# A change to a kernel

A Trainium2 kernel in raw Bass. Each change is traced through the code before it is run; then its result is given, and at the end why.

## The inputs

From the reference program:

~~~python
kernel_name = 'mk_sandwich_d1_jaxref_r8_2a0493'
~~~

The reference program's inputs, by name, type and shape:

~~~text
L0_attn_x: float32 [4, 512, 256]
L0_attn_Wq: float32 [2048, 256]
L0_attn_Wkv: float32 [256, 256]
L0_attn_Wkvh: float32 [32, 256]
L0_attn_Wg: float32 [32, 256]
L0_attn_Wout: float32 [256, 2048]
L0_ffn_router: float32 [256, 8]
L0_ffn_w_up_gate: float32 [8, 256, 352]
L0_ffn_w_down: float32 [8, 176, 256]
L0_ffn_shared_w_up_gate: float32 [256, 1408]
L0_ffn_shared_w_down: float32 [704, 256]
~~~

## The kernel

This version passes the check below. Parts that the changes do not touch are left out, as marked.

~~~python
from contextlib import ExitStack
import numpy as np
import concourse.bass as bass
from concourse import mybir
F32 = mybir.dt.float32
F32R = mybir.dt.float32r
BF16 = mybir.dt.bfloat16
U32 = mybir.dt.uint32
ALU = mybir.AluOpType
ACT = mybir.ActivationFunctionType
AX = mybir.AxisListType
P = 128
# ... lines 13 to 17 left out
S_BANKS = [[3], [2, 0], [1]]
# ... lines 19 to 23 left out
def decoder_layer(nc, x, wq, w0, wout, cos_t, sin_t, ident, causal, before, iota8,
                  router, w_up, w_dn, sw_up, sw_dn, out, dims):
    B, SEQ, H, D, E, NE, NS, CAP, HID, SHID = dims
# ... lines 27 to 29 left out
    EO = E // P
    UNITS = H * B
    H2 = HID - P
    UPW = 3 * P - (P - 64 - H2)
# ... lines 34 to 36 left out
    ST = CAP // P
    HC = CAP // 2
    SH = 3
    PART = [SH * P, NS * SHID - SH * P]
    SHW = [[min(P, w - i * P) for i in range(SH)] for w in PART]
    SHG = [[1 if 2 * w <= P else 2 for w in ws] for ws in SHW]
# ... lines 43 to 51 left out
    RUNS = shared_runs()
    RUNS_IN = [sum(1 for r in RUNS if r[3] <= part) for part in range(2)]
# ... lines 54 to 58 left out
    xg_dram = nc.dram_tensor("slot_inputs", [NE * CAP, E], F32).ap()
    yg_dram = nc.dram_tensor("slot_outputs", [NE * CAP, E], F32).ap()
    x_v = x.rearrange("(b t p) e -> b p t e", p=P, t=TPB)
    out_v = out.rearrange("(b t p) e -> b p t e", p=P, t=TPB)
    with ExitStack() as ctx:
        def sem(name):
            return ctx.enter_context(nc.semaphore(name))
        ps = [ctx.enter_context(nc.psum_tensor(f"ps{i}", [P, 512], F32)) for i in range(8)]
# ... lines 67 to 71 left out
        KB = 1024
        SLAB = 207 * KB
        ctx.enter_context(nc.sbuf_tensor("slab", [P, SLAB // 4], F32))
        def place(name, at, shape, dt=F32):
            return nc.alloc_sbuf_tensor_at(name, [P] + list(shape), dt, offset=slab0 + at)
        X_AT, XT_HI, XT_LO, Y_AT = 0, 16 * KB, 32 * KB, 48 * KB
        R1 = 64 * KB
        R2 = R1 + 40 * KB
        PT_AT = R2 + 72 * KB
        ROPE = PT_AT + 10 * KB
        SW0 = ROPE + 4 * KB
        small_at = [SW0 + EO * 2 * PART[0] * 4]
        def small(name, shape, dt=F32):
# ... lines 85 to 87 left out
            assert small_at[0] <= SLAB
# ... lines 89 to 102 left out
        wq_hi = place("wq_hi", R1, [H, EO, D], F32R)
        wq_lo = place("wq_lo", R1 + 16 * KB, [H, EO, D], F32R)
        wq_raw = place("wq_raw", R1 + 16 * KB, [H, EO * D])
        kt = place("kt", R1 + 32 * KB, [T])
        wo_hi = place("wo_hi", R2, [H, E], F32R)
        wo_lo = place("wo_lo", R2 + 16 * KB, [H, E], F32R)
        wo_raw = place("wo_raw", R2 + 16 * KB, [H, E])
        vp = place("vp", R2 + 32 * KB, [TILES, D])
        q_lo = place("q_lo", R2 + 40 * KB, [2, SEQ], F32R)
        k_lo = place("k_lo", R2 + 44 * KB, [2, SEQ], F32R)
        prob = place("prob", R2 + 48 * KB, [2, PACKED])
        inv_row = place("inv_row", R2 + 58 * KB, [2, SEQ])
        o_t = place("o_t", R2 + 62 * KB, [SEQ])
        o_hi = place("o_hi", R2 + 64 * KB, [2, SEQ], F32R)
        o_lo = place("o_lo", R2 + 68 * KB, [2, SEQ], F32R)
        pt = place("pt", PT_AT, [2, PACKED])
        rope_sb = place("rope_sb", ROPE, [2 * SEQ])
        cos_sb, sin_sb = rope_sb[:, 0:SEQ], rope_sb[:, SEQ:2 * SEQ]
        xn = place("xn", R1 + 8 * KB, [2, TPB, E])
        w0_hi = place("w0_hi", R2 + 2 * KB, [EO, 3 * P], F32R)
        w0_lo = place("w0_lo", R2 + 5 * KB, [EO, 3 * P], F32R)
        f_t, fcum_t, kvh_t, hc_t = (
            place(n, R2 + 8 * KB + k * 2 * KB, [SEQ])[:, :] for k, n in enumerate(("f_t", "fcum_t", "kvh_t", "hc_t")))
        ones_t = place("ones_t", SW0, [SEQ])[:, :]
        k_sw = place("k_sw", R2 + 42 * KB, [SEQ])
        k_cos = place("k_cos", R2 + 46 * KB, [SEQ])
        causal_f = place("causal_f", R2 + 66 * KB, [P])
        before_f = place("before_f", R2 + 66 * KB + 512, [P])
        w0_raw = place("w0_raw", R2 + 67 * KB, [EO, 3 * P])
        xn2 = place("xn2", R1, [TILES, E])
        GR = 20
        got = place("got", R1, [GR, E])
        after = [R1 + 20 * KB]
        def routing(name, shape, dt=F32):
            at = after[0]
            after[0] += int(np.prod(shape)) * 4
            assert after[0] <= R1 + 24 * KB
            return place(name, at, shape, dt)
        oh, pos_sb, pos_oh = routing("oh", [2, TILES, NE]), routing("pos_sb", [TILES, NE]), routing("pos_oh", [2, TILES, NE])
        slot, slot_in = routing("slot", [2, TILES]), routing("slot_in", [2, TILES])
        WN = max(2 * EO * UPW, EO * 2 * PART[0])
        assert 2 * WN * 4 <= 16 * KB
        w_hi = place("w_hi", R1 + 24 * KB, [WN], F32R)
        w_lo = place("w_lo", R1 + 24 * KB + WN * 4, [WN], F32R)
        def split_view(n, at=0):
            return [w[:, at:at + EO * n].rearrange("p (o n) -> p o n", o=EO) for w in (w_hi, w_lo)]
        sw_hl = [split_view(2 * w) for w in PART]
        up_hl = [split_view(UPW, r * EO * UPW) for r in range(2)]
# ... lines 151 to 156 stand in the diff
        dn_sb = place("dn_sb", at, [2, 2, E])
        at += 4 * E * 4
        sw_raw.append(place("sw_raw1", at, [EO, 2 * PART[1]])[:, :, :])
        at += EO * 2 * PART[1] * 4
# ... lines 161 to 167 stand in the diff
        at += SH * SEQ * 4
        yo = place("yo", at, [ST, E])[:, :, :]
        at += ST * E * 4
        LO = 64
        hid_hi, hid2_both, hid_lo = (place(n, at + k * CAP * 4, [CAP], F32R) for k, n in enumerate(("hid_hi", "hid2_both", "hid_lo")))
# ... lines 173 to 179 stand in the diff
        logit, top, top_f = (place(n, ROPE + 2 * KB + k * TILES * NE * 4, [TILES, NE]) for k, n in enumerate(("logit", "top", "top_f")))
        top_at = place("top_at", ROPE + 2 * KB + 3 * TILES * NE * 4, [TILES, NE], U32)
        out_shift = place("out_shift", ROPE, [TILES])
        id_f = small("id_f", [P])
        causal_row = small("causal_row", [SEQ])
        zeros = small("zeros", [E])
        vcol = small("vcol", [TPB, B * H])
        stats = small("stats", [TILES, 6])
        mv = small("mv", [TILES, 2])
# ... lines 189 to 197 left out
        iota_sb = small("iota_sb", [NE])
        group_w = [TPB * (B - 1), TPB]
        chosen, counts = ([small(f"{n}{g}", [NE, w], BF16) for g, w in enumerate(group_w)] for n in ("chosen", "counts"))
        same_expert = small("same_expert", [NE, group_w[0]], BF16)
        same_expert2 = small("same_expert2", [NE, group_w[1]], BF16)
# ... lines 203 to 230 left out
        pt_psum, pt_first_ready, pt_rest_ready = sem("pt_psum"), sem("pt_first_ready"), sem("pt_rest_ready")
        o_psum, o_ready, o_hi_ready, o_lo_ready = sem("o_psum"), sem("o_ready"), sem("o_hi_ready"), sem("o_lo_ready")
        proj_psum, y_taken = sem("proj_psum"), sem("y_taken")
        y_n_ready, x2_ready = sem("y_n_ready"), sem("x2_ready")
        xt2_psum, xt2_hi, xt2_lo = sem("xt2_psum"), sem("xt2_hi"), sem("xt2_lo")
        var2_ready, rstd2_ready, std2_ready, shift_ready = (
            sem("var2_ready"), sem("rstd2_ready"), sem("std2_ready"), sem("shift_ready"))
        xn2_ready, out_normed = sem("xn2_ready"), sem("out_normed")
        zeros_made, slots_cleared = sem("zeros_made"), sem("slots_cleared")
# ... lines 240 to 245 stand in the diff
        chosen_ready, pos_psum, pos_taken, slots_ready = (
            sem("chosen_ready"), sem("pos_psum"), sem("pos_taken"), sem("slots_ready"))
        scattered = sem("scattered")
        xg_in, up_in, dn_in = ([sem(f"{n}{r}") for r in range(2)] for n in ("xg_in", "up_in", "dn_in"))
        up_hi_ready, up_ready = sem("up_hi_ready"), sem("up_ready")
        xg_psum, xg_hi_ready, xg_ready = sem("xg_psum"), sem("xg_hi_ready"), sem("xg_ready")
        gu_psum, silu_ready, gu_free = sem("gu_psum"), sem("silu_ready"), sem("gu_free")
# ... lines 253 to 259 stand in the diff
        LAST_LN = [(b * TPB, (b + 1) * TPB) for b in range(B - 1)] + [(t, t + 2) for t in (TILES - 4, TILES - 2)]
        def tok(b):
            return slice(b * SEQ, (b + 1) * SEQ)
        def head(i):
            return i % H
        def batch(i):
            return i // H
        def back_step(b):
            return H * (b + 1) + 1
# ... lines 269 to 283 left out
        def xg_dst(buf, o):
            return buf[:, :, XG_W:CAP] if o is None else buf[:, o, 0:XG_W]
# ... lines 286 to 295 left out
        def group_tiles(g):
            return slice(GROUPS[g][0] * TPB, (GROUPS[g][-1] + 1) * TPB)
        def sw_cols(part, i):
            g, w = 2 * P * i, SHW[part][i]
            return ((g, g + w), (g + w, g + 2 * w)) if SHG[part][i] == 2 else ((g, g + 2 * w),)
        def sh_products(j, i, n):
            part = j // B
            return part * B * sum(SHG[0]) + j % B * sum(SHG[part]) + sum(SHG[part][:i]) + n
        def three_pass(pe, psum, w_hi, w_lo, m_hi, m_lo):
            for o in range(EO):
                for j, (w, m) in enumerate(((w_hi, m_hi), (w_hi, m_lo), (w_lo, m_hi))):
# ... lines 307 to 311 left out
        def _(sp):
# ... lines 313 to 348 left out
            def load_shared(part):
                for n, a, at, p_, a2, at2, w in RUNS:
                    if p_ == part:
                        wide, wide2 = min(P, SHID - a * P), SHW[part][a2]
# ... lines 353 to 379 left out
            for n, a, at, part, a2, at2, w in RUNS:
                sp.dma_start(sdn_sb[at2:at2 + w, part, a2, :], sw_dn[at:at + w, n, a, :]).then_inc(sdn_in, 16)
# ... lines 382 to 388 left out
            def load_slots(e, r):
                sp.dma_start(xg[:, r, :, :], xg_dram[bass.ds(e * CAP, CAP), :].rearrange("(p s) e -> p s e", p=P)) \
# ... lines 391 to 398 left out
            def expert_steps(e0, last):
                for r in range(2):
# ... lines 401 to 407 left out
                    sp.dma_start(yg_dram[bass.ds(e * CAP, CAP), :].rearrange("(p s) e -> p s e", p=P), yo) \
# ... lines 409 to 411 left out
            with sp.Fori(0, NE // 2 - 1) as pair:
                expert_steps(pair * 2, False)
            expert_steps(NE - 2, True)
# ... lines 415 to 423 left out
        def _(act):
# ... lines 425 to 440 left out
            def head_of(b):
                for o in range(EO):
                    act.wait_ge(xt_psum, b * EO + o + 1)
                    act.copy(xt_hi[:, o, tok(b)], ps[TURN_BANKS[b][o]][:]).then_inc(xt_hi_ready, 1)
            def gates_of(b):
                act.wait_ge(gate_psum, b + 1)
                rows, src = slice(2 * H * b, 2 * H * (b + 1)), ps[GATE_BANK[b]]
                if b:
                    act.copy(kvh_t[rows, :], src[0:2 * H, :])
# ... lines 450 to 456 left out
            def values_of(b):
                act.wait_ge(v_psum, b + 1)
                act.copy(vp[:, b * TPB:(b + 1) * TPB, :], ps[VALUE_BANK[b]][:]).then_inc(v_ready, 1)
            def head_of_wq(h0, h1):
                act.wait_ge(wq_in[h0 // WCH], 16)
                act.copy(wq_hi[:, h0:h1, :, :].rearrange("p h o d -> p (h o d)"),
                         wq_raw[:, h0:h1, :].rearrange("p h n -> p (h n)")).then_inc(wq_hi_ready, 1)
            def head_of_wo(h):
                act.wait_ge(wo_in[h // WCH], 16)
                act.copy(wo_hi[:, h, :], wo_raw[:, h, :]).then_inc(wo_hi_ready, 1)
            def swap_q(i):
# ... lines 468 to 470 left out
                act.copy(q_sw[0:64, :], ps_qo[64:128, :])
                act.copy(q_sw[64:128, :], ps_qo[0:64, :]).then_inc(q_swapped, 1)
            def exps(i, groups=range(3)):
                for k in groups:
                    tiles = S_BANKS[k]
# ... lines 476 to 478 left out
                    for nt in tiles:
# ... lines 480 to 491 left out
            def head_of_keys(i):
# ... lines 493 to 495 left out
                act.copy(k_hi[:, i % 2, :], kh_row[:, i % 2, :]).then_inc(kh_hi_ready, 1)
            def head_of_queries(i):
# ... lines 498 to 500 left out
                act.copy(q_hi[:, i % 2, :], q_sw[:]).then_inc(q_hi_ready, 1)
            def head_of_output(i):
# ... lines 503 to 505 left out
                act.copy(o_hi[:, i % 2, :], o_t[:]).then_inc(o_hi_ready, 1)
# ... lines 507 to 509 left out
                for t in range(TPB):
                    g = b * TPB + t
                    act.activation(xn2[:, g, :], x_sb[:, g, :], ACT.Identity, scale=rstd[:, g:g + 1],
                                   bias=shift[:, g:g + 1]).then_inc(xn2_ready, 1)
            def turned_head(b):
                for o in range(EO):
                    act.wait_ge(xt2_psum, b * EO + o + 1)
                    act.copy(xt_hi[:, o, tok(b)], ps[turn_bank(b, o)][:]).then_inc(xt2_hi, 1)
            def silus(j, tiles=range(SH)):
# ... lines 519 to 525 stand in the diff
                    ins = act.copy(logit_rows[32 * n:32 * (n + 1), :], ps[bank][0:32, :])
                ins.then_inc(logit_copied, 1)
            def factors_as_columns(k):
                act.wait_ge(vcol_psum, k + 1)
                if k:
                    src = ps[5][:].rearrange("p (m b c) -> p m b c", m=TPB, b=B)[:, :, 1:, H:]
                    act.copy(vcol[:, :, H:].rearrange("p m (b h) -> p m b h", b=B - 1), src).then_inc(vcol_ready, 1)
                else:
                    src = ps[3][:, 0:TPB * 2 * H].rearrange("p (m c) -> p m c", m=TPB)[:, :, H:]
                    act.copy(vcol[:, :, 0:H], src).then_inc(vcol_ready, 1)
            std_of_first()
            act.wait_ge(w0_in, 16)
            act.copy(w0_hi[:], w0_raw[:]).then_inc(w0_hi_ready, 1)
# ... lines 539 to 592 left out
                    head_of_wo(wo_head(i))
            turned_head(1)
            x_normed(2)
            turned_head(2)
            def first_sum(j):
                for half in range(2):
                    act.wait_ge(sy_psum, 2 * j + half + 1)
                    t = j * TPB + 2 * half
                    act.copy(y_sb[:, t:t + 2, :].rearrange("p t e -> p (t e)"), ps[6 + half][:]).then_inc(sy_taken, 1)
# ... lines 602 to 615 stand in the diff
            first_sum(3)
            def expert_head(e):
                for k, (bank, dst) in enumerate(XG_BANKS):
                    act.wait_ge(xg_psum, 3 * e + (k + 1))
                    act.copy(xg_dst(xg_hi, dst), xg_src(bank)).then_inc(xg_hi_ready, 1)
            def expert_steps(e0, last):
                for r in range(2):
                    e = e0 + r
                    for c in range(2):
# ... lines 625 to 633 left out
                    for k, (t0, n) in enumerate(YO_BANKS):
                        act.wait_ge(yo_psum, 3 * e + (k + 1))
                        act.copy(yo[:, t0:t0 + n, :], ps[6 + k % 2][:, 0:n * E]).then_inc(yo_ready, 1)
            def down_head(e, r):
                act.wait_ge(dn_in[r], 8 * (e - r) + 16)
                act.copy(dn_hi, dn_sb[:, r, 0, :])
                act.copy(dn2_both[0:LO, :], dn_sb[0:LO, r, 1, :])
                act.copy(dn2_both[LO:LO + H2, :], dn_sb[0:H2, r, 1, :]).then_inc(dn_hi_ready, 1)
            act.sem_inc(yo_ready, 3)
            expert_head(0)
# ... lines 644 to 653 stand in the diff
                for t in range(t0, t1):
                    act.activation(y_sb[:, t, :], y_sb[:, t, :], ACT.Identity, scale=rstd[:, t:t + 1],
                                   bias=out_shift[:, t:t + 1]).then_inc(out_normed, 1)
        @block.tensor
        def _(pe):
            pe.wait_ge(id_in, 16)
            def turn_x(b):
                pe.wait_ge(xn_ready, (b + 1) * TPB)
                if b == 2:
# ... lines 663 to 675 left out
            def gates(b):
# ... lines 677 to 680 left out
                project_rows(ps[GATE_BANK[b]][:], slice(2 * P, 3 * P), b).then_inc(gate_psum, 1)
            def keys(b):
                if b >= 2:
                    pe.wait_ge(v_ready, b)
                project_rows(ps[KEY_BANK[b]][:], slice(0, P), b).then_inc(k_psum, 1)
            def values(b):
                for t in range(TPB):
                    ts = slice(b * SEQ + t * P, b * SEQ + (t + 1) * P)
# ... lines 689 to 708 left out
            def scores(i, groups=range(3)):
# ... lines 710 to 712 left out
                for k in groups:
                    tiles = S_BANKS[k]
                    if i:
                        pe.wait_ge(exp_ready, 3 * (i - 1) + (k + 1))
                    for nt in tiles:
                        bank, at = s_slot(nt)
                        w = P * (nt + 1)
                        qs = slice(nt * P, (nt + 1) * P)
                        passes = ((q_rot, kh),) if i < PLAIN else ((q_hi, k_hi), (q_hi, k_lo), (q_lo, k_hi))
                        for j, (q_, k_) in enumerate(passes):
                            ins = pe.matmul(ps_s[bank][:, at:at + w], q_[:, r, qs], k_[:, r, 0:w],
                                            start=(nt == tiles[0] and j == 0),
                                            stop=(nt == tiles[-1] and j == len(passes) - 1))
# ... lines 726 to 744 left out
            def weigh_values(i):
# ... lines 746 to 751 left out
                for k, tiles in enumerate(PT_BANKS):
                    pe.wait_ge(pt_rest_ready, 2 * i + k) if k else pe.wait_ge(pt_first_ready, i + 1)
                    for mt in tiles:
                        cols = slice(COL_AT[mt], COL_AT[mt] + SEQ - mt * P)
# ... lines 756 to 758 left out
            def gather_output(i):
# ... lines 760 to 765 left out
                for j, (w, o_) in enumerate(((wo_hi, o_hi), (wo_lo, o_hi), (wo_hi, o_lo))):
# ... lines 767 to 784 left out
            def logits(g):
                for n, b in enumerate(GROUPS[g]):
# ... lines 787 to 797 left out
            def positions(g):
                pe.wait_ge(chosen_ready, g + 1)
                ts = group_tiles(g)
                dst = ps[TOKEN_BANK[g]][:, POS_AT:POS_AT + (ts.stop - ts.start) * NE]
# ... lines 802 to 852 left out
            def shared_up(j, tiles=range(SH)):
                c = j % B
                sw_hi, sw_lo = sw_hl[j // B]
                for i in tiles:
                    if j % B:
                        pe.wait_ge(s_hid_ready, (j - 1) * SH + i + 1)
                    for k, (a, z) in enumerate(sw_cols(j // B, i)):
                        three_pass(pe, ps[2 * i + k][0:z - a, :], lambda o: sw_hi[:, o, a:z], lambda o: sw_lo[:, o, a:z],
# ... lines 861 to 878 stand in the diff
            shared_up(0, [0])
            pe.wait_ge(logit_copied, 1)
            shared_up(0, [1])
            pe.wait_ge(y_taken, 2 * B)
            turn_logits(0)
            shared_up(0, range(2, SH))
# ... lines 885 to 891 stand in the diff
            shared_down(0)
            pe.wait_ge(sy_taken, 1)
            logits(1)
            shared_up(2, [0])
            pe.wait_ge(sy_taken, 2)
            turn_logits(1)
            shared_up(2, range(1, SH))
            positions(1)
# ... lines 900 to 912 left out
            def expert_up(e, r, c):
                m = 2 * e + c
                cs = slice(c * HC, (c + 1) * HC)
                w_hi_, w_lo_ = up_hl[r]
                for k, (a, z) in enumerate(((0, P), (P, 2 * P), (2 * P, UPW))):
# ... lines 918 to 923 left out
            def expert_down(e):
                pe.wait_ge(dn_ready, e + 1)
                for k, (t0, n) in enumerate(YO_BANKS):
# ... lines 927 to 929 left out
                    for q in range(n):
                        ts = slice((t0 + q) * P, (t0 + q + 1) * P)
# ... lines 932 to 949 left out
            pe.wait_ge(s_hid_ready, B * SH)
            turn_slots(0, 0)
            pe.wait_ge(sy_taken, 2 * B)
            with pe.Fori(0, NE // 2 - 1) as pair:
                expert_steps(pair * 2, False)
            expert_steps(NE - 2, True)
            pe.wait_ge(sw_split, 2)
            shared_up(B)
            pe.wait_ge(yo_ready, 3 * NE + 3)
# ... lines 959 to 963 left out
        def _(dve):
# ... lines 965 to 977 left out
            def stats_of_x(b):
                ts = slice(b * TPB, (b + 1) * TPB)
# ... lines 980 to 987 left out
                if b:
                    done(ins)
                    dve.tensor_scalar(neg_mean[:, ts], mv[:, ts, 0], -1.0, None, ALU.mult)
# ... lines 991 to 993 left out
            def normalize_first():
                dve.wait_ge(std_ready, 1)
                done(dve.reciprocal(rstd[:, 0:TPB], std[:, 0:TPB]))
                for t in range(TPB):
                    dve.tensor_scalar(xn[:, 0, t, :], x_sb[:, t, :], mv[:, t, 0:1], rstd[:, t:t + 1],
                                      ALU.subtract, ALU.mult).then_inc(xn_ready, 1)
            def rest_of(b):
                for o in range(EO):
                    dve.wait_ge(xt_hi_ready, b * EO + o + 1)
                    dve.tensor_tensor(xt_lo[:, o, tok(b)], ps[TURN_BANKS[b][o]][:],
                                      xt_hi[:, o, tok(b)].bitcast(F32), ALU.subtract).then_inc(xt_lo_ready, 1)
            def cos_of_keys(b):
# ... lines 1006 to 1008 left out
                dve.scalar_tensor_tensor(k_cos[:], ps[KEY_BANK[b]][:], -SCALE, cos_sb, ALU.mult, ALU.mult) \
# ... lines 1010 to 1015 left out
            def products_of_gates(k):
                n = 2 * H * B if k else 2 * H
                dve.memset(fcum_t[0:n, 0:1], 1.0)
                done(dve.tensor_tensor_scan(fcum_t[0:n, 1:SEQ], f_t[0:n, 0:SEQ - 1], ones_t[0:n, 0:SEQ - 1], 1.0,
                                            ALU.mult, ALU.mult))
            def scaled_gates(k):
                n = 2 * H * B if k else 2 * H
                done(dve.tensor_tensor(kvh_t[0:n, :], kvh_t[0:n, :] if k else ps[GATE_BANK[0]][0:n, :], fcum_t[0:n, :], ALU.mult))
            def sums_of_gates(k):
# ... lines 1025 to 1028 left out
                dve.tensor_tensor_scan(hc_t[0:n, :], ones_t[0:n, :], kvh_t[0:n, :], 0.0, ALU.mult, ALU.add).then_inc(hc_ready, 1)
            def cos_q(i):
                dve.wait_ge(q_swapped, i + 1)
                dve.tensor_tensor(q_cos[:], ps_qo[:], cos_sb, ALU.mult).then_inc(q_cos_ready, 1)
            def maxima(i, groups=range(3)):
                for k in groups:
                    dve.wait_ge(s_psum, 3 * i + (k + 1))
                    for nt in S_BANKS[k]:
                        bank, at = s_slot(nt)
                        s_ = ps_s[bank][:, at:at + P * (nt + 1)]
                        ins = dve.tensor_tensor_reduce(s_, s_, causal_row[:, (NT - 1 - nt) * P:], 1.0, BIG, ALU.add, ALU.min,
                                                       neg_max[:, i % 2, nt:nt + 1])
                    ins.then_inc(max_ready, 1)
            def rest_turned(i):
# ... lines 1043 to 1045 left out
                for k in (1, 2):
                    dve.wait_ge(pt_psum, 3 * i + (k + 1))
                    for mt in PT_BANKS[k]:
                        bank, at = pt_slot(mt)
                        w = SEQ - mt * P
                        ins = dve.tensor_scalar(pt[:, i % 2, COL_AT[mt]:COL_AT[mt] + w], ps_pt[bank][:, at:at + w],
                                                vcol[:, mt, col:col + 1], None, ALU.mult)
                    ins.then_inc(pt_rest_ready, 1)
            def rest_of_keys(i):
                dve.wait_ge(kh_hi_ready, i + 1 - PLAIN)
                dve.tensor_tensor(k_lo[:, i % 2, :], kh_row[:, i % 2, :], k_hi[:, i % 2, :].bitcast(F32), ALU.subtract) \
                    .then_inc(kh_ready, 1)
            def divide_output(i):
# ... lines 1059 to 1062 left out
                dve.tensor_tensor(o_t[:], ps_qo[:], inv_row[:, i % 2, :], ALU.mult).then_inc(o_ready, 1)
# ... lines 1064 to 1070 left out
            def rest_of_wo(h):
                dve.wait_ge(wo_hi_ready, h + 1)
                dve.tensor_tensor(wo_lo[:, h, :], wo_raw[:, h, :], wo_hi[:, h, :].bitcast(F32), ALU.subtract) \
                    .then_inc(wo_ready, 1)
            def take_back(b):
                dve.wait_ge(proj_psum, H * (b + 1))
                for half in range(2):
                    dve.tensor_copy(y_back[:, half, tok(b)], ps_acc[half][:]).then_inc(y_taken, 1)
# ... lines 1079 to 1093 left out
            def normalize_y(b, t):
                dve.wait_ge(rstd2_ready, 2 * b + 1)
                g = b * TPB + t
                dve.tensor_scalar(y_tile(b, t), y_tile(b, t), mv[:, g, 0:1], rstd[:, g:g + 1],
                                  ALU.subtract, ALU.mult).then_inc(y_n_ready, 1)
# ... lines 1099 to 1101 left out
            def shift_of(ts, shift):
                dve.scalar_tensor_tensor(shift[:, ts], mv[:, ts, 0], -1.0, rstd[:, ts], ALU.mult, ALU.mult) \
                    .then_inc(shift_ready, 1)
            def scale_x2(b):
                dve.wait_ge(rstd2_ready, 2 * b + 2)
                shift_of(slice(b * TPB, (b + 1) * TPB), shift)
            def rest_of_turned(b):
                for o in range(EO):
                    dve.wait_ge(xt2_hi, b * EO + o + 1)
                    dve.tensor_tensor(xt_lo[:, o, tok(b)], ps[turn_bank(b, o)][:], xt_hi[:, o, tok(b)].bitcast(F32),
                                      ALU.subtract).then_inc(xt2_lo, 1)
            def split_shared(n):
# ... lines 1114 to 1117 left out
                dve.tensor_tensor(sw_lo, sw_raw[n], sw_hi.bitcast(F32), ALU.subtract).then_inc(sw_split, 1)
            def first_scaled_keys(i):
                dve.wait_ge(kh_row_in[i], 16)
                dve.wait_ge(kt_ready, 1)
                dve.tensor_tensor(kh[:, i, :], kt[:, tok(0)], kh_row[:, i, :], ALU.mult).then_inc(kh_ready, 1)
# ... lines 1123 to 1194 left out
            def choose(g):
# ... lines 1196 to 1199 left out
                done(dve.tensor_copy(logit[:, ts, :].rearrange("p (b t) e -> p t b e", b=n), turned[:, :, :, 0:NE]))
# ... lines 1201 to 1206 left out
                ins = dve.tensor_tensor(gap[:, ts], top[:, ts, 1], top[:, ts, 0], ALU.subtract)
# ... lines 1208 to 1211 left out
                for k in range(2):
                    ins = dve.tensor_tensor(oh[:, k, ts, :], iota_sb[:].unsqueeze(1).to_broadcast([P, nt, NE]),
                                            top_f[:, ts, k:k + 1].to_broadcast([P, nt, NE]), ALU.is_equal)
                done(ins)
                done(dve.tensor_tensor(chosen[g][:].rearrange("p e t -> p t e"), oh[:, 0, ts, :], oh[:, 1, ts, :], ALU.add))
                ins = dve.tensor_tensor_scan(counts[g][:].rearrange("p e t -> p (e t)"),
                                             (same_expert, same_expert2)[g][:].rearrange("p e t -> p (e t)"),
                                             chosen[g][:].rearrange("p e t -> p (e t)"), 0.0, ALU.mult, ALU.add)
                if g:
                    done(ins)
                    last = group_w[g - 1] - 1
                    ins = dve.tensor_tensor(counts[g][:], counts[g][:],
                                            counts[g - 1][:, :, last:last + 1].to_broadcast([P, NE, nt]), ALU.add)
                ins.then_inc(chosen_ready, 1)
            def find_slots(g):
# ... lines 1227 to 1229 left out
                done(dve.tensor_copy(pos_sb[:, ts, :].rearrange("p t e -> p e t"),
                                     ps[TOKEN_BANK[g]][:, POS_AT:POS_AT + nt * NE].rearrange("p (e t) -> p e t", e=NE)))
                dve.sem_inc(pos_taken, 1)
                for k in range(2):
                    ins = dve.tensor_tensor(pos_oh[:, k, ts, :], oh[:, k, ts, :], pos_sb[:, ts, :], ALU.mult)
                done(ins)
                done(dve.tensor_reduce(pos[:, :, ts], pos_oh[:, :, ts, :], AX.X, ALU.add))
                expert_of = top_f[:, ts, 0:2].rearrange("p t k -> p k t")
                dve.scalar_tensor_tensor(slot[:, :, ts], expert_of, float(CAP), pos[:, :, ts], ALU.mult, ALU.add)
                done(dve.tensor_scalar(keep[:, :, ts], pos[:, :, ts], float(CAP), None, ALU.is_lt))
                done(dve.scalar_tensor_tensor(slot_in[:, :, ts], keep[:, :, ts], -SKIP, slot[:, :, ts],
                                              ALU.mult, ALU.add))
                dve.tensor_scalar(at_in[:, :, ts], slot_in[:, :, ts], SKIP, None, ALU.add).then_inc(slots_ready, 1)
# ... lines 1243 to 1255 stand in the diff
                    t = (j % B) * TPB + 2 * half
                    dst = y_sb[:, t:t + 2, :].rearrange("p t e -> p (t e)")
                    dve.tensor_tensor(dst, ps[6 + half][:], dst, ALU.add).then_inc(sy_taken, 1)
            rest_of_turned(1)
            rest_of_turned(2)
            take_back(B - 1)
            stats_of_y(B - 1)
            variances(B - 1)
            for t in range(TPB):
                normalize_y(B - 1, t)
            dve.wait_ge(y_n_ready, TPB * B)
            done(dve.tensor_tensor(x_sb[:, (B - 1) * TPB:, :].rearrange("p (o t) e -> p o (t e)", o=EO),
                                   x_sb[:, (B - 1) * TPB:, :].rearrange("p (o t) e -> p o (t e)", o=EO),
                                   y_back[:, :, tok(B - 1)], ALU.add))
# ... lines 1270 to 1287 stand in the diff
            done(dve.reciprocal(cw[:, 0, :], den[:]))
            done(dve.tensor_tensor(cw[:, 1, :], cw[:, 0, :], egap[:], ALU.mult))
            done(dve.tensor_tensor(cw[:], cw[:], keep[:], ALU.mult))
            def expert_rest(e):
                for k, (bank, o) in enumerate(XG_BANKS):
                    dve.wait_ge(xg_hi_ready, 3 * e + (k + 1))
                    dve.tensor_tensor(xg_dst(xg_lo, o), xg_src(bank), xg_dst(xg_hi, o).bitcast(F32),
                                      ALU.subtract).then_inc(xg_ready, 1)
            def expert_steps(e0, last):
                for r in range(2):
                    e = e0 + r
                    for c in range(2):
                        m = 2 * e + c
                        cs = slice(c * HC, (c + 1) * HC)
                        dve.wait_ge(silu_ready, 2 * m + 1)
                        dve.wait_ge(gu_psum, 3 * m + 2)
                        dve.tensor_tensor(hid[:, c, :], sg[:, c, :], ps[4][:, 0:HC], ALU.mult).then_inc(gu_free, 1)
# ... lines 1305 to 1307 left out
                        dve.tensor_tensor(hid_lo[:, cs], hid[:, c, :], hid_hi[:, cs].bitcast(F32),
                                          ALU.subtract).then_inc(hid_ready, 1)
                        dve.wait_ge(silu_ready, 2 * m + 2)
                        dve.tensor_tensor(hid2[0:H2, c, :], sg2[0:H2, c, :], ps[5][64:64 + H2, 0:HC],
                                          ALU.mult).then_inc(gu_free, 1)
# ... lines 1313 to 1315 left out
                        dve.tensor_tensor(hid2_both[LO:LO + H2, cs], hid2[0:H2, c, :],
                                          hid2_both[0:H2, cs].bitcast(F32), ALU.subtract).then_inc(hid_ready, 1)
# ... lines 1318 to 1320 left out
            dve.memset(dn2_lo[0:LO + H2, :].bitcast(F32), 0.0).then_inc(pad_ready, 1)
            dve.memset(hid2_both[32:LO, :].bitcast(F32), 0.0).then_inc(pad_ready, 1)
            dve.wait_ge(pad_ready, 2)
            expert_rest(0)
            with dve.Fori(0, NE // 2 - 1) as pair:
                expert_steps(pair * 2, False)
            expert_steps(NE - 2, True)
            split_shared(1)
            def routed_sum(pair):
# ... lines 1330 to 1336 stand in the diff
                                                 ALU.mult, ALU.add).then_inc(got_used, 1)
                dve.wait_ge(got_used, 4 * (pair + 1))
            def piece_stats(n):
                t0, t1 = LAST_LN[n]
                dve.wait_ge(sy_taken, 2 * B + t1 // 2)
                tile_stats(t0, t1, lambda t: y_sb[:, t, :])
                mean_and_var(t0, t1).then_inc(var2_ready, 1)
            def piece_scale(n):
                ts = slice(*LAST_LN[n])
# ... lines 1346 to 1348 left out
            shared_hidden(B)
            for b in range(B - 1):
                shared_hidden(B + b + 1)
                for half in range(2):
                    routed_sum(2 * b + half)
# ... lines 1354 to 1356 left out
            for half in range(2):
                routed_sum(2 * (B - 1) + half)
            for half in range(2):
                shared_sum(2 * B - 1, [half])
                piece_stats(B - 1 + half)
                piece_scale(B - 1 + half)
# ... lines 1363 to 1366 left out
        def _(pool):
# ... lines 1368 to 1370 left out
            pool.tensor_tensor(w0_lo[:], w0_raw[:], w0_hi[:].bitcast(F32), ALU.subtract).then_inc(w0_split, 1)
            def rest_of_wq(h0, h1):
                pool.wait_ge(wq_hi_ready, wq_part(h0) + 1)
                hs = slice(h0, h1)
                pool.tensor_tensor(wq_lo[:, hs, :, :].rearrange("p h o d -> p (h o d)"),
                                   wq_raw[:, hs, :].rearrange("p h n -> p (h n)"),
                                   wq_hi[:, hs, :, :].bitcast(F32).rearrange("p h o d -> p (h o d)"),
                                   ALU.subtract).then_inc(wq_ready, 1)
            def inverse_std(b):
                ts = slice(b * TPB, (b + 1) * TPB)
# ... lines 1381 to 1383 left out
                pool.tensor_tensor(shift[:, ts], neg_mean[:, ts], rstd[:, ts], ALU.mult).then_inc(xshift_ready, 1)
            def constants():
# ... lines 1386 to 1389 left out
                pool.tensor_tensor(rt_lo[:], rt_raw[:], rt_hi[:].bitcast(F32), ALU.subtract)
                pool.memset(causal_row[:, 0:SEQ - P], 0.0)
                pool.tensor_scalar(causal_row[:, SEQ - P:], causal_f[:], -1.0, None, ALU.mult).then_inc(consts_made, 1)
            def roped_keys(b):
                pool.wait_ge(k_swapped, b + 1)
                pool.tensor_tensor(k_sw[:], k_sw[:], sin_sb, ALU.mult).then_inc(k_sin_ready, 1)
# ... lines 1396 to 1398 left out
            def sin_q(i):
                pool.wait_ge(q_swapped, i + 1)
                pool.tensor_tensor(q_sw[:], q_sw[:], sin_sb, ALU.mult).then_inc(q_sin_ready, 1)
# ... lines 1402 to 1408 left out
            def rest_of_queries(i):
                pool.wait_ge(q_hi_ready, i + 1 - PLAIN)
                pool.tensor_tensor(q_lo[:, i % 2, :], q_sw[:], q_hi[:, i % 2, :].bitcast(F32), ALU.subtract) \
                    .then_inc(q_ready, 1)
            def scale_keys(i):
                pool.wait_ge(kh_row_in[i % 2], 16 * (i // 2 + 1))
                pool.tensor_tensor(kh_row[:, i % 2, :], kt[:, tok(batch(i))], kh_row[:, i % 2, :], ALU.mult) \
                    .then_inc(kh_scaled, 1)
            def rest_of_output(i):
                pool.wait_ge(o_hi_ready, i + 1)
                pool.tensor_tensor(o_lo[:, i % 2, :], o_t[:], o_hi[:, i % 2, :].bitcast(F32), ALU.subtract) \
                    .then_inc(o_lo_ready, 1)
            def add_y(b, half):
                pool.wait_ge(y_n_ready, TPB * b + 2 * half + 2)
                t0 = b * TPB + 2 * half
                xs = x_sb[:, t0:t0 + 2, :].rearrange("p t e -> p (t e)")
                pool.tensor_tensor(xs, xs, y_back[:, half, tok(b)], ALU.add).then_inc(x2_ready, 1)
            def inverse_std2(b, k):
                pool.wait_ge(var2_ready, 2 * b + k + 1)
                ts = slice(b * TPB, (b + 1) * TPB)
# ... lines 1429 to 1448 left out
            for i in range(UNITS):
# ... lines 1450 to 1455 left out
                for b in range(B - 1):
                    n = i - back_step(b)
                    if n == 2 or n == 9:
                        inverse_std2(b, n // 9)
                    if n == 5 or n == 7:
                        add_y(b, n // 7)
                if i + 3 < UNITS:
                    rest_of_queries(i + 3)
# ... lines 1464 to 1471 stand in the diff
                pool.wait_ge(slots_ready, g + 1)
                for t in range(ts.start, ts.stop):
                    for k in range(2):
                        pool.indirect_dma_start(
                            xg_dram[:, :], bass.IndirectOffsetOnAxis(ap=at_in[:, k, t:t + 1], axis=0), xn2[:, t, :],
                            None, bounds_check=NE * CAP - 1, oob_is_err=False).then_inc(scattered, 16)
            def split_up(e, r, first):
                hi, lo = up_hl[r]
# ... lines 1480 to 1484 left out
                pool.tensor_tensor(lo, up_raw[:, r, :, :], hi.bitcast(F32), ALU.subtract).then_inc(up_ready, 1)
            def rest_of_down(e, r):
                pool.wait_ge(dn_hi_ready, e + 1)
                pool.tensor_tensor(dn_lo, dn_sb[:, r, 0, :], dn_hi.bitcast(F32), ALU.subtract)
                pool.tensor_tensor(dn2_lo[0:H2, :], dn_sb[0:H2, r, 1, :], dn2_both[0:H2, :].bitcast(F32),
                                   ALU.subtract).then_inc(dn_ready, 1)
            pool.wait_ge(s_psum_g, sh_products(B, 0, 0))
            pool.wait_ge(pad_ready, 1)
            for e in range(NE + 1):
                if e < NE:
                    split_up(e, e % 2, e < 2)
                if e:
                    rest_of_down(e - 1, (e - 1) % 2)
            pool.wait_ge(scattered, 2 * TILES * 16)
            pool.wait_ge(rows_known, len(GROUPS))
            pool.wait_ge(yo_stored, 16 * NE + 16)
            for g in range(2 * TILES):
                k, t = g // 2 % 2, g // 4 * 2 + g % 2
                if g >= GR:
                    pool.wait_ge(got_used, g - GR + 1)
# ... lines 1505 to 1511 stand in the diff
def kernel(**inputs):
    import numpy as _np
    import concourse.bacc as _bacc
    from concourse import mybir as _mybir
    from concourse.bass_utils import run_bass_kernel_spmd as _run
    x, wq, wkv, wkvh, wg, wout, router, w_ug, w_dn, sw_ug, sw_dn = (_np.asarray(inputs[n]) for n in (
        "L0_attn_x", "L0_attn_Wq", "L0_attn_Wkv", "L0_attn_Wkvh", "L0_attn_Wg", "L0_attn_Wout", "L0_ffn_router",
        "L0_ffn_w_up_gate", "L0_ffn_w_down", "L0_ffn_shared_w_up_gate", "L0_ffn_shared_w_down"))
    B, SEQ, E = x.shape
    D = wkv.shape[0] // 2
    H = wq.shape[0] // D
    NE, HID = w_dn.shape[:2]
    J = sw_dn.shape[0]
    NS = 2
    EO = E // 128
    CAP = int(_np.ceil(B * SEQ * 2 / NE * 1.25))
# ... lines 1528 to 1530 left out
    ug = _np.zeros((NE, E, 2 * 128 + 64 + H2), x.dtype)
# ... lines 1532 to 1534 left out
    dn = _np.zeros((NE, 128, 2, E), x.dtype)
    dn[:, :, 0], dn[:, :H2, 1] = w_dn[:, :128], w_dn[:, 128:]
    tiles = [(i, min(128, SHID - i)) for i in range(0, SHID, 128)]
    sug = _np.stack([rows(_np.concatenate([sw_ug[:, q + n * SHID + i:q + n * SHID + i + w]
                                           for i, w in tiles for q in (0, J)], axis=1)) for n in range(NS)])
    sdn = _np.zeros((128, NS, len(tiles), E), x.dtype)
    for n in range(NS):
        for a, (i, w) in enumerate(tiles):
# ... lines 1543 to 1550 left out
    arrays = {
# ... lines 1552 to 1560 left out
        "iota8": _np.tile(_np.arange(NE, dtype=f32), (128, 1)),
        "router": rows(_np.concatenate([router, _np.zeros((E, 32 - NE), router.dtype)], axis=1)),
        "w_up": ug.reshape(NE, EO, 128, -1).transpose(0, 2, 1, 3),
# ... lines 1564 to 1571 left out
    decoder_layer(nc, *args, out, (B, SEQ, H, D, E, NE, NS, CAP, HID, SHID))
    r = _run(nc, [arrays], core_ids=[0])
    return r.results[0]["out_0_dram"].reshape(B, SEQ, E)
~~~

## The check

Each version is built for the chip and then run in the instruction-level simulator with its race detector on. The run must end, and the outputs must be finite and agree with the reference within bounds. A version can fail by a data race, a semaphore race, a deadlock, NaN or inf, wrong values, a read of memory that it has not written, or a refusal by the build. The simulator fills memory that was never written with NaN and refuses most reads of bytes that still belong to an earlier tile.

## Change 1, to the kernel above

~~~diff
--- before.py
+++ after.py
@@ -151,6 +151,7 @@
         sw_raw = [place("sw_raw0", SW0, [EO, 2 * PART[0]])[:, :, :]]
         at = R2
         sdn_sb = place("sdn_sb", at, [2, SH, E])
+        sdn_lo = place("sdn_lo", at, [2, SH, E], F32R)
         at += 2 * SH * E * 4
         up_raw = place("up_raw", at, [2, EO, UPW])
         at += 2 * EO * UPW * 4
@@ -161,7 +162,7 @@
         xg = place("xg", at, [2, ST, E])
         assert at + 2 * ST * E * 4 <= R2 + 32 * KB
         at = R2 + 32 * KB
-        s_hid = place("s_hid", at, [2, SH, SEQ])
+        s_hi = place("s_hi", at, [2, SH, SEQ], F32R)
         hid, hid2, sg, sg2 = (place(n, at + k * 2 * HC * 4, [2, HC]) for k, n in enumerate(("hid", "hid2", "sg", "sg2")))
         at += 2 * SH * SEQ * 4
         s_sg = place("s_sg", at, [SH, SEQ])
@@ -173,7 +174,10 @@
         at += 3 * CAP * 4
         dn_hi, dn2_both, dn_lo, dn2_lo = (place(n, at + k * E * 4, [E], F32R)[:, :]
                                           for k, n in enumerate(("dn_hi", "dn2_both", "dn_lo", "dn2_lo")))
-        assert at + 4 * E * 4 <= R2 + 72 * KB
+        at += 4 * E * 4
+        sdn_hi = [place("sdn_hi0", at, [SH, E], F32R), place("sdn_hi1", R1 + 24 * KB + 2 * WN * 4, [SH, E], F32R)]
+        assert at + SH * E * 4 <= R2 + 72 * KB and 2 * WN * 4 + SH * E * 4 <= 16 * KB
+        s_lo = place("s_lo", PT_AT, [SH, SEQ], F32R)
         xg_hi = place("xg_hi", PT_AT, [EO, CAP], F32R)
         xg_lo = place("xg_lo", PT_AT + 5 * KB, [EO, CAP], F32R)
         logit_rows = place("logit_rows", ROPE, [SEQ])
@@ -240,6 +244,8 @@
         sw_in, sdn_in, sw_split_hi, sw_split = sem("sw_in"), sem("sdn_in"), sem("sw_split_hi"), sem("sw_split")
         s_psum_g, s_silu, s_hid_ready, sy_psum, sy_taken = (
             sem("s_psum_g"), sem("s_silu"), sem("s_hid_ready"), sem("sy_psum"), sem("sy_taken"))
+        s_hi_ready, s_lo_ready, sdn_hi_ready, sdn_ready = (
+            sem("s_hi_ready"), sem("s_lo_ready"), sem("sdn_hi_ready"), sem("sdn_ready"))
         logit_psum, logit_copied, token_psum = (
             sem("logit_psum"), sem("logit_copied"), sem("token_psum"))
         gap_ready, egap_ready, rows_known = sem("gap_ready"), sem("egap_ready"), sem("rows_known")
@@ -253,7 +259,7 @@
         pad_ready, hid_hi_ready, hid_ready = sem("pad_ready"), sem("hid_hi_ready"), sem("hid_ready")
         dn_hi_ready, dn_ready = sem("dn_hi_ready"), sem("dn_ready")
         yo_psum, yo_ready, yo_stored = sem("yo_psum"), sem("yo_ready"), sem("yo_stored")
-        got_in = [sem(f"got_in{r}") for r in range(GR)]
+        got_in = [sem(f"got_in{r}") for r in range(GR // 2)]
         got_used = sem("got_used")
         out_ready = {"pool": sem("out_ready_pool"), "dve": sem("out_ready_dve")}
         stored = sem("stored")
@@ -519,7 +525,21 @@
                 for i in tiles:
                     w = SHW[j // B][i]
                     act.wait_ge(s_psum_g, sh_products(j, i, 1))
+                    if j:
+                        act.wait_ge(s_lo_ready, (j - 1) * SH + i + 1)
                     act.activation(s_sg[0:w, i, :], ps[2 * i][0:w, :], ACT.Silu).then_inc(s_silu, 1)
+            def hidden_heads(j, tiles=range(SH)):
+                for i in tiles:
+                    w = SHW[j // B][i]
+                    act.wait_ge(s_hid_ready, j * SH + i + 1)
+                    if j >= 2:
+                        act.wait_ge(sy_psum, 2 * (j - 1))
+                    act.copy(s_hi[0:w, j % 2, i, :], s_sg[0:w, i, :]).then_inc(s_hi_ready, 1)
+            def hidden(j):
+                silus(j, [0, 1])
+                hidden_heads(j, [0])
+                silus(j, [2])
+                hidden_heads(j, [1, 2])
             def logits_copied(g):
                 act.wait_ge(logit_psum, g + 1)
                 for n, bank in enumerate(LOGIT_BANKS[g]):
@@ -602,14 +622,19 @@
             logits_copied(0)
             silus(0, [0, 1])
             x_normed(B - 1)
-            silus(0, range(2, SH))
-            silus(1)
+            hidden_heads(0, [0])
+            silus(0, [2])
+            hidden_heads(0, [1, 2])
+            silus(1, [0, 1])
+            hidden_heads(1, [0])
+            silus(1, [2])
             turned_head(B - 1)
+            hidden_heads(1, [1, 2])
             first_sum(0)
             logits_copied(1)
-            silus(2)
+            hidden(2)
             first_sum(1)
-            silus(3)
+            hidden(3)
             act.wait_ge(gap_ready, 1)
             act.activation(egap[:], gap[:], ACT.Exp).then_inc(egap_ready, 1)
             first_sum(2)
@@ -644,10 +669,10 @@
             with act.Fori(0, NE // 2 - 1) as pair:
                 expert_steps(pair * 2, False)
             expert_steps(NE - 2, True)
-            silus(B)
+            hidden(B)
             for n, (t0, t1) in enumerate(LAST_LN):
                 if n + 1 < B:
-                    silus(B + n + 1)
+                    hidden(B + n + 1)
                 act.wait_ge(var2_ready, 2 * B + n + 1)
                 act.activation(std[:, t0:t1], mv[:, t0:t1, 1], ACT.Sqrt, bias=eps_sb[:, 0:1]).then_inc(std2_ready, 1)
                 act.wait_ge(shift_ready, B + n + 1)
@@ -861,18 +886,25 @@
                                    lambda o: xt_hi[:, o, tok(c)], lambda o: xt_lo[:, o, tok(c)]).then_inc(s_psum_g, 1)
             def shared_down(j):
                 n = j // B
-                pe.wait_ge(s_hid_ready, (j + 1) * SH)
                 for half in range(2):
+                    if half == 0:
+                        pe.wait_ge(s_hi_ready, (j + 1) * SH)
+                        pe.wait_ge(sdn_ready, n + 1)
                     if j % B:
                         pe.wait_ge(sy_taken, 2 * j - 1 + half)
                     if j == 1 and half == 1:
                         pe.wait_ge(pos_taken, 2)
-                    for q in range(2):
-                        t = 2 * half + q
-                        for i in range(SH):
-                            ins = pe.matmul(ps[6 + half][:, q * E:(q + 1) * E],
-                                            s_hid[0:SHW[n][i], j % 2, i, t * P:(t + 1) * P], sdn_sb[0:SHW[n][i], n, i, :],
-                                            start=(i == 0), stop=(i == SH - 1))
+                    for k in range(3):
+                        if k == 2 and half == 0:
+                            pe.wait_ge(s_lo_ready, (j + 1) * SH)
+                        for q in range(2):
+                            ts = slice((2 * half + q) * P, (2 * half + q + 1) * P)
+                            for i in range(SH):
+                                w = SHW[n][i]
+                                s_ = s_lo[0:w, i, ts] if k == 2 else s_hi[0:w, j % 2, i, ts]
+                                d_ = sdn_lo[0:w, n, i, :] if k == 1 else sdn_hi[n][0:w, i, :]
+                                ins = pe.matmul(ps[6 + half][:, q * E:(q + 1) * E], s_, d_,
+                                                start=(k == 0 and q == 0 and i == 0), stop=(k == 2 and q == 1 and i == SH - 1))
                     ins.then_inc(sy_psum, 1)
             pe.wait_ge(sw_split, 1)
             logits(0)
@@ -885,7 +917,6 @@
             shared_up(1, [0, 1])
             positions(0)
             shared_up(1, range(2, SH))
-            pe.wait_ge(sdn_in, 16 * len(RUNS))
             pe.wait_ge(pos_taken, 1)
             pe.wait_ge(s_hid_ready, SH + 1)
             turn(B - 1)
@@ -1243,13 +1274,26 @@
                 done(dve.tensor_scalar(pos[:, :, ts], pos[:, :, ts], float(CAP - 1), None, ALU.min))
                 dve.scalar_tensor_tensor(at_out[:, :, ts], expert_of, float(CAP), pos[:, :, ts], ALU.mult, ALU.add) \
                     .then_inc(rows_known, 1)
-            def shared_hidden(j, tiles=range(SH)):
+            def products(j, tiles):
                 for i in tiles:
                     w, n = SHW[j // B][i], SHG[j // B][i]
                     ups = ps[2 * i + 1][0:w, :] if n == 2 else ps[2 * i][w:2 * w, :]
                     dve.wait_ge(s_silu, j * SH + i + 1)
                     dve.wait_ge(s_psum_g, sh_products(j, i, n))
-                    dve.tensor_tensor(s_hid[0:w, j % 2, i, :], s_sg[0:w, i, :], ups, ALU.mult).then_inc(s_hid_ready, 1)
+                    dve.tensor_tensor(s_sg[0:w, i, :], s_sg[0:w, i, :], ups, ALU.mult).then_inc(s_hid_ready, 1)
+            def hidden_rests(j, tiles):
+                for i in tiles:
+                    w = SHW[j // B][i]
+                    dve.wait_ge(s_hi_ready, j * SH + i + 1)
+                    if j:
+                        dve.wait_ge(sy_psum, 2 * j)
+                    dve.tensor_tensor(s_lo[0:w, i, :], s_sg[0:w, i, :], s_hi[0:w, j % 2, i, :].bitcast(F32),
+                                      ALU.subtract).then_inc(s_lo_ready, 1)
+            def shared_hidden(j):
+                products(j, [0, 1])
+                hidden_rests(j, [0])
+                products(j, [2])
+                hidden_rests(j, [1, 2])
             def shared_sum(j, halves=range(2)):
                 for half in halves:
                     dve.wait_ge(sy_psum, 2 * j + half + 1)
@@ -1270,18 +1314,22 @@
             dve.sem_inc(x2_ready, 1)
             stats_of_x2(B - 1)
             variances(B - 1)
-            shared_hidden(0, [0, 1])
+            products(0, [0, 1])
             scale_x2(B - 1)
             choose(0)
-            shared_hidden(0, range(2, SH))
-            shared_hidden(1, [0])
+            hidden_rests(0, [0])
+            products(0, [2])
+            hidden_rests(0, [1, 2])
+            products(1, [0])
             find_slots(0)
-            shared_hidden(1, range(1, SH))
+            products(1, [1, 2])
             rest_of_turned(B - 1)
-            shared_hidden(2, [0])
+            hidden_rests(1, range(SH))
+            products(2, [0])
             choose(1)
-            shared_hidden(2, range(1, SH))
+            products(2, [1, 2])
             find_slots(1)
+            hidden_rests(2, range(SH))
             shared_hidden(3)
             dve.wait_ge(egap_ready, 1)
             done(dve.tensor_scalar(den[:], egap[:], 1.0, None, ALU.add))
@@ -1330,7 +1378,7 @@
                 for k in range(2):
                     for t in range(2 * pair, 2 * pair + 2):
                         g = 4 * pair + 2 * k + t % 2
-                        dve.wait_ge(got_in[g % GR], 16 * (g // GR + 1))
+                        dve.wait_ge(got_in[g % GR // 2], 32 * (g // GR + 1))
                         if k == 1:
                             dve.wait_ge(got_used, g - 1)
                         dve.scalar_tensor_tensor(y_sb[:, t, :], got[:, g % GR, :], cw[:, k, t:t + 1], y_sb[:, t, :],
@@ -1464,8 +1512,22 @@
                 if i and wq_head(i - 1) is not None:
                     rest_of_wq(wq_head(i - 1), wq_head(i - 1) + 1)
             rest_of_output(UNITS - 1)
+            def split_shared_down(n):
+                full = sum(1 for w in SHW[n] if w == P)
+                parts = [(slice(0, P), slice(0, full))] + [(slice(0, w), slice(i, i + 1)) for i, w in enumerate(SHW[n]) if w < P]
+                for ws, ts in parts:
+                    ins = pool.tensor_copy(sdn_hi[n][ws, ts, :], sdn_sb[ws, n, ts, :])
+                ins.then_inc(sdn_hi_ready, 1)
+                pool.wait_ge(sdn_hi_ready, n + 1)
+                for ws, ts in parts:
+                    ins = pool.tensor_tensor(sdn_lo[ws, n, ts, :], sdn_sb[ws, n, ts, :], sdn_hi[n][ws, ts, :].bitcast(F32),
+                                             ALU.subtract)
+                ins.then_inc(sdn_ready, 1)
             inverse_std2(B - 1, 0)
+            pool.wait_ge(sdn_in, 16 * len(RUNS))
+            split_shared_down(0)
             inverse_std2(B - 1, 1)
+            split_shared_down(1)
             pool.wait_ge(slots_cleared, 8 * 16)
             for g in range(len(GROUPS)):
                 ts = group_tiles(g)
@@ -1505,7 +1567,7 @@
                 pool.indirect_dma_start(
                     got[:, g % GR, :], None, yg_dram[:, :],
                     bass.IndirectOffsetOnAxis(ap=at_out[:, k, t:t + 1], axis=0),
-                    bounds_check=NE * CAP - 1, oob_is_err=False).then_inc(got_in[g % GR], 16)
+                    bounds_check=NE * CAP - 1, oob_is_err=False).then_inc(got_in[g % GR // 2], 16)
             for t in range((B - 1) * TPB):
                 pool.wait_ge(out_normed, t + 1)
                 pool.tensor_tensor(y_sb[:, t, :], x_sb[:, t, :], y_sb[:, t, :], ALU.add).then_inc(out_ready["pool"], 1)
~~~

### Trace

1. Hunks in order.
 - sdn_lo F32R is placed on sdn_sb's bytes. s_hid becomes s_hi (F32R, same place and size). New are sdn_hi0 (after dn2_lo), sdn_hi1 (R1+24K+2·WN·4) and s_lo (PT_AT).
 - Four semaphores are added: s_hi_ready, s_lo_ready, sdn_hi_ready, sdn_ready. got_in shrinks from 20 to 10.
 - ACT: silus waits s_lo_ready; hidden_heads and hidden are new; the schedule is interleaved.
 - PE: shared_down becomes three passes with one start per bank 6/7, and the sdn_in wait moves away.
 - DVE: products runs in place in s_sg, hidden_rests writes s_lo, and the order is new; the got_in wait becomes 32·(…).
 - Pool: split_shared_down(0/1) is added around inverse_std2; gathers increment the paired got_in.

2. Sizes. first_sum(0..3) gives B=4. q*E in a 512 bank, with EO=2, gives E=256. SEQ=512, TILES=16, NE=8, CAP=640 (xg_lo sits 5 KB after xg_hi, 2·640·4=5120). UPW ≤ 384, so WN = 1536.
 R2 in bytes: 32768 + s_hi 12288 + s_sg 6144 + yo 5120 + hid trio 7680 + dn four 4096 = 68096; + 3072 = 71168 ≤ 73728. R1: 12288+3072 = 15360 ≤ 16384. Both asserts hold. Semaphores: +4 −10, fewer than before.

3. sdn_hi0 covers R2+68096..71168. Does it hit live data? o_hi is R2+65536..69632 and o_lo R2+69632..73728, both read by PE in gather_output. Pool writes sdn_hi0 after `inverse_std2(B - 1, 0)`, whose `pool.wait_ge(var2_ready, 2 * b + k + 1)` is 7. DVE reaches that increment after `take_back(B-1)`, which waits `proj_psum, H*(b+1)`. All gathers are complete by then, so the overlap is ordered.

4. sdn_hi1 covers R1+36K..39K and overlaps kt (R1+32K..40K). kt's printed late reader is Pool's own scale_keys, inside the unit loop before the split; first_scaled_keys on DVE is far earlier. w_lo ends exactly at R1+36K, and xn2, got and routing stay below R1+24K. The experts never touch it, so it survives until shared_down(4..7).

5. s_lo at PT_AT, 6144 bytes, overlaps pt, xg_hi and xg_lo. Its first write is hidden_rests(0), after take_back(3), so PE's reads of pt are past. xg_hi is first written in expert_head(0), after `first_sum(3)` waited sy_psum 8, meaning shared_down(3) has read s_lo. At j=4, DVE waits s_hi_ready 13, behind s_psum_g of shared_up(B), issued by PE after the last expert; matmuls complete in program order, per the Trainium skill's TensorE page. Ordered in both directions.

6. sdn_sb to sdn_lo, in place on Pool: the copy to sdn_hi reads sdn_sb first, then `pool.wait_ge(sdn_hi_ready, n + 1)`, then the subtraction reads and writes the same element. Who filled the bytes? The DMAs over RUNS, closed by `sdn_in, 16 * len(RUNS)`. Rows are 0:128 for full tiles and 0:w for the partial one, the same rows PE reads. The increment sits on the last Pool instruction only. Each Q7 core runs its share in order and completion needs all eight, so it covers the earlier one. Both operands are in SBUF, legal for Pool.
 The sdn_in wait leaves PE; its job is taken by `sdn_ready, n + 1`. Could SP's sdn load wait on something behind inverse_std2(3,1)? SP lines 353-379 are left out; nothing printed shows such a wait.

7. s_sg hazards. ACT writes silu; DVE products waits s_silu and rewrites in place; ACT's copy waits s_hid_ready j·3+i+1; DVE's rest waits s_hi_ready, which follows ACT's wait on the product, so DVE's own read after write is closed by that round trip. The next silu waits s_lo_ready (j−1)·3+i+1: j=1,i=0 is 1; j=7,i=2 is 21.
 s_hi buffer j%2 was last read by shared_down(j−2), which ends at sy_psum 2(j−1); ACT waits that value. s_lo was last read by shared_down(j−1), ending at 2j; DVE waits that.

8. PSUM. Bank 6+half receives columns 0:256 and 256:512. start is set only for k=0,q=0,i=0: it clears the whole bank over the quadrants written, M=128, so all four. q=1's first write finds clear bits and overwrites, then accumulates. Passes are s_hi·sdn_hi, s_hi·sdn_lo, s_lo·sdn_hi, all F32R with equal w. Would an old start on q=1 have cleared q=0's bits mid-group? That flag is gone. The values become a split product.

9. Deadlock in the first half.
 - DVE products(0,[0,1]), scale_x2, choose(0), rests(0,[0]) wants s_hi_ready 1. ACT does silus(0,[0,1]), x_normed(3) after scale_x2, then head(0,0). turn_logits(0) precedes shared_up(0,[2]), so choose(0) is fed.
 - products(0,[2]) needs s_silu 3, which ACT gives after head(0,0). rests(0,[1,2]) follows heads, giving s_lo 3. silus(1,[0,1]) waits 1 and 2; products(1,[0]) gives s_hid 4; PE's positions(0) needs s_hid 1,2.
 - products(1,[1,2]) needs s_silu 6, given after head(1,0) at s_hid 4. PE turn(3) needs pos_taken 1 and s_hid 4. turned_head(3), rest_of_turned(3), then rests(1) wants s_hi 6 and sy_psum 2. shared_down(0) needs s_hi 3, sdn_ready 1, s_lo 3. No cycle.

10. Middle: ACT first_sum(0), logits_copied(1), hidden(2). products(2,[0]) needs s_silu 7 (s_lo 4). silus(2,[1]) needs shared_up(2,[1]), after turn_logits(1), whose copy ACT has done. products(2,[1,2]) needs silus(2,[2]) after head(2,0), with sy_psum 2. rests(2) wants sy_psum 4: shared_down(1) needs sy_taken 1 and 2, pos_taken 2 from find_slots(1), which precedes rests(2). hidden(3) needs s_lo 7..9; rests(3) needs sy_psum 6, from shared_down(2) with sy_taken 3,4 out of first_sum(1), before hidden(3). PE lines 900-912 are unseen.

11. Tail: rests(5) needs sy_psum 10. shared_down(4) has j%B=0, so no sy_taken wait, only s_hi 15 from ACT's hidden(4) and s_lo 15 from shared_hidden(4). rests(6) needs 12; shared_down(5) needs sy_taken 9,10 from shared_sum(4), which belongs to the preceding pass (1354-1356 hidden). ACT hidden(6) follows var2_ready of piece 0, given in that pass too. The last, rests(7), needs 14 and shared_down(6) needs sy_taken 11,12. PE's loop lines are not printed.

12. got_in pairs. g=0 and 1 increment sem 0; DVE waits 32, so both landed. Can g=20's +16 stand in for g=1? It follows got_used ≥ 1, after the wait for 32. g=20,21 need 64; 21 needs got_used 2, given by g=1, consumed before g=20. The last, g=30,31, use sem 5 at 64. No substitution and no cycle.

13. Weighing. The riskiest access is sdn_hi0 over o_hi/o_lo, closed by var2_ready 7 behind proj_psum. What remains is left-out SP and PE order. The forecast is that it passes.

Verdict before the run: it passes the check (chance of passing: 82 in 100).

### Result

The version passed the check. It also gave the right result on a Trainium2 chip.

## Why change 1 passed

A near version deadlocked:

~~~text
DeadlockException: Deadlock detected!
simulate(): machine quiescent with 13 timeline(s) still parked — deadlock:
  Core 0: DVE waits for ACT, ACT waits for DVE.
  The program has branches, so an instruction said to be still to come may never run.
  Core 0: DVE is stuck at I-10660 (TensorTensor, kernel.py:1139): xt2_hi (Sem180) is 6 and must be >= 7. ACT I-2622 (TensorCopy, kernel.py:523) would add 1, but comes 1 instruction after I-2620, where ACT is stuck; 1 more instruction would add to it.
  Core 0: ACT is stuck at I-2620 (TensorCopy, kernel.py:537): s_hid_ready (Sem196) is 5 and must be >= 6. DVE I-10668 (TensorTensor, kernel.py:1280) would add 1, but comes 5 instructions after 
~~~

From that version to this one:

~~~diff
--- before.py
+++ after.py
@@ -626,6 +626,9 @@
             silus(0, [2])
             hidden_heads(0, [1, 2])
-            hidden(1)
+            silus(1, [0, 1])
+            hidden_heads(1, [0])
+            silus(1, [2])
             turned_head(B - 1)
+            hidden_heads(1, [1, 2])
             first_sum(0)
             logits_copied(1)
@@ -1320,16 +1323,12 @@
             products(1, [0])
             find_slots(0)
-            products(1, [1])
+            products(1, [1, 2])
             rest_of_turned(B - 1)
-            hidden_rests(1, [0])
-            products(1, [2])
-            hidden_rests(1, [1, 2])
+            hidden_rests(1, range(SH))
             products(2, [0])
             choose(1)
-            products(2, [1])
-            hidden_rests(2, [0])
-            products(2, [2])
-            hidden_rests(2, [1, 2])
+            products(2, [1, 2])
             find_slots(1)
+            hidden_rests(2, range(SH))
             shared_hidden(3)
             dve.wait_ge(egap_ready, 1)
~~~

The tightest place is the ACT/DVE order around unit j=1. DVE's `rest_of_turned(B - 1)` waits for `xt2_hi` 3·2+0+1 = 7, which only ACT's `turned_head(B - 1)` supplies. ACT's `hidden_heads(1, [1, 2])` waits for `s_hid_ready` 5 and 6, which only DVE's `products` supplies.

The near version called `hidden(1)` whole before `turned_head(B - 1)`, so ACT wanted 6 first. DVE ran only `products(1, [1])` before `rest_of_turned(B - 1)`, reaching 5. The message shows exactly that pair: ACT at `s_hid_ready` 5 needing 6, and DVE at `xt2_hi` 6 needing 7, each increment sitting later in the other's stream.

This version turns both orders. ACT issues `silus(1, [2])`, then `turned_head(B - 1)`, then `hidden_heads(1, [1, 2])`. DVE issues `products(1, [1, 2])` before `rest_of_turned(B - 1)`. From DVE's half of this handshake `s_silu` 6 needs `s_hid_ready` 4 and `s_lo_ready` 3, both already given; it also needs PE's product behind `s_psum_g`, which does not wait for `xt2_hi` 7 or `s_hid_ready` 6. By the code either reordering alone opens this cycle; not run. The diff also removes a second cycle that the near run never reached: its `hidden_rests(2, [0])` stood before `find_slots(1)` and waits for `sy_psum` 4, while `shared_down(1)` waits for `pos_taken` 2, which only `find_slots(1)` gives. This version puts `hidden_rests(2, range(SH))` after `find_slots(1)`.

The rule comes from the code and the message: each engine runs its stream in order, so no wait may depend on an increment behind the other engine's blocked wait when that wait in turn depends on an increment behind this one.

The trace in hindsight. Step 9 decided it: it walked `products(1,[1,2])`, `turned_head(3)`, `rest_of_turned(3)` and the rests, and found "No cycle", the exact place where the near version stopped. Step 10 also cleared the second place, with `find_slots(1)` before `rests(2)`. One word is false, without consequence: step 11 says that `shared_down(4)` needs "only" `s_hi` 15 and `s_lo` 15, but it also waits for `sdn_ready` 2, which Pool gives long before. Step 13 named `sdn_hi0` as the riskiest access, while the near run points at the ordering in step 9.

Steps 6, 10 and 11 rested on left-out lines: SP's lines before its down-weight load, PE's middle part, and the tail loops of DVE and PE. The completed run settles those doubts as to deadlock in the simulator, and the chip gave the right result too.

To carry over. When a helper that waits on another engine is split or interleaved with other handshakes, write both engines' streams side by side and check that each awaited increment stands before the other engine's next blocking wait on this one.
